# A change to a kernel

A Trainium2 kernel in raw Bass. Each change is traced through the code before it is run; then its result is given, and at the end why.

## The inputs

From the reference program:

~~~python
kernel_name = 'mk_gnn_ffn_d2_gnn_r8_9b8248'
~~~

The reference program's inputs, by name, type and shape:

~~~text
x: float32 [6250, 256]
src: int32 [100000]
dst: int32 [100000]
edge_attr_128: float32 [100000, 128]
L0_gnn_W: float32 [256, 8, 32]
L0_gnn_att_src: float32 [8, 32]
L0_gnn_att_dst: float32 [8, 32]
L0_gnn_bias: float32 [256]
L0_ffn_gamma: float32 [256]
L0_ffn_beta: float32 [256]
L0_ffn_Wr: float32 [256, 8]
L0_ffn_br: float32 [8]
L0_ffn_W1: float32 [8, 256, 512]
L0_ffn_b1: float32 [8, 512]
L0_ffn_W2: float32 [8, 512, 256]
L0_ffn_b2: float32 [8, 256]
L1_gnn_W_edge: float32 [128, 256]
L1_gnn_b_edge: float32 [256]
L1_gnn_W1: float32 [256, 256]
L1_gnn_b1: float32 [256]
L1_gnn_W2: float32 [256, 256]
L1_gnn_b2: float32 [256]
L1_gnn_eps: float32 []
L1_gnn_gamma: float32 [256]
L1_gnn_beta: float32 [256]
L1_ffn_router_w1: float32 [256, 128]
L1_ffn_router_b1: float32 [128]
L1_ffn_router_w2: float32 [128, 6]
L1_ffn_router_b2: float32 [6]
L1_ffn_expert_w1: float32 [6, 256, 256]
L1_ffn_expert_b1: float32 [6, 256]
L1_ffn_expert_w2: float32 [6, 256, 256]
L1_ffn_expert_b2: float32 [6, 256]
L1_ffn_expert_w3: float32 [6, 256, 256]
L1_ffn_expert_b3: float32 [6, 256]
~~~

## The kernel

This version passes the check below. Parts that the changes do not touch are left out, as marked.

~~~python
import concourse.bass as bass
from concourse import mybir
from contextlib import ExitStack
fp32 = mybir.dt.float32
bf16 = mybir.dt.bfloat16
i32 = mybir.dt.int32
i16 = mybir.dt.int16
u32 = mybir.dt.uint32
ALU = mybir.AluOpType
ACT = mybir.ActivationFunctionType
AX = mybir.AxisListType
P = 128
N = 6250
D = 256
KD = D // P
E = 100000
HEADS = 8
# ... lines 18 to 22 left out
NT = -(-N // P)
FULL_T = N // P
TAIL = N - FULL_T * P
CB = 8
EB = CB * P
NB = -(-E // EB)
NCH = NB * CB
LAST_E = E - (NB - 1) * EB
CQ = -(-NCH // P)
LAST_ROWS = NCH - (CQ - 1) * P
COUNT_AT, FURTHER_AT = 6, 12
BODIES_FIELD = 255
FIELD, FURTHER_FIELD = 63, (1 << 14) - 1
# ... lines 36 to 41 left out
EN = ET * P
PARTS = 3
# ... lines 44 to 49 stand in the diff
MSG = HEADS * HW
SC = 2 * CB
NS = NCH // SC
SLOTS = 4
PT = PARTS * 2 * HEADS
# ... lines 55 to 62 left out
def gather_semaphore(nc, mem, name):
    return mem.top.enter_context(nc.semaphore(name))
# ... lines 65 to 70 left out
    mem.used = []
def body_pairs(eng, mem, body):
    at = slice(body, body + 1) if isinstance(body, int) else bass.ds(body, 1)
    word = eng.value_load(mem.ranges[0:1, at])
    first = eng.snap((word & FIELD).with_bounds(min_val=0, max_val=NT - 1))
    count = eng.snap(((word >> COUNT_AT) & FIELD).with_bounds(min_val=1, max_val=NT))
# ... lines 77 to 84 stand in the diff
    out = []
    for word in words:
        first = eng.snap((word & FIELD).with_bounds(min_val=0, max_val=NT - 1))
        count = eng.snap(((word >> COUNT_AT) & FIELD).with_bounds(min_val=1, max_val=NT))
        further = eng.snap(((word >> FURTHER_AT) & FURTHER_FIELD).with_bounds(min_val=0, max_val=NB * (NT - 1)))
        out.append((first, count, further))
    return out
def phase_front(nc, mem, a):
    WN = MSG + HEADS
    XB, HB_ = 2, 2
    with ExitStack() as ctx:
        sb = lambda n, s, d=fp32: ctx.enter_context(nc.sbuf_tensor(f"fr_{n}", s, d))
        pb = lambda n, s: ctx.enter_context(nc.psum_tensor(f"fr_{n}", s, fp32))
        sem = lambda n: new_semaphore(nc, mem, ctx, f"fr_{n}")
# ... lines 99 to 106 left out
        any_falls, unsorted = sb("any_falls", [P, 1]), sb("unsorted", [1, 1])
        first_reset = sb("first_reset", [1, 1])
# ... lines 109 to 114 stand in the diff
        ends = sb("ends", [NS, 2, SC * P])
        any_end = sb("any_end", [NS, 2, SC])
# ... lines 117 to 132 left out
        made, zeroed, x_tail_in = sem("made"), sem("zeroed"), sem("x_tail_in")
        shortened = sem("shortened")
        x_in = [sem(f"x_in{n}") for n in range(NR)]
# ... lines 136 to 141 stand in the diff
        xs_ready, tr_done, xt_ready = sem("xs_ready"), sem("tr_done"), sem("xt_ready")
        h_done, h_taken, a_taken = sem("h_done"), sem("h_taken"), sem("a_taken")
        h_stored = [sem(f"h_stored{s}") for s in range(HB_)]
        block = ctx.enter_context(nc.Block(no_gpsimd_drain=True))
# ... lines 146 to 149 left out
        QUADS = [(of, q, min(4, CQ - q)) for of in range(2) for q in range(0, CQ, 4)]
# ... lines 151 to 176 left out
        def _(sp):
# ... lines 178 to 199 left out
            for w in range(2):
                sp.dma_start(mem.range_flat[w, :].rearrange("(q b) -> q b", b=BQ), mm_t[:, w, :]).then_inc(back, 16)
            sp.wait_ge(stored, 80)
            for w in range(2):
                sp.dma_start(ends[:, w, :], mem.reset_flat[w:w + NCH * P].rearrange("(k e) -> k e", k=NS)).then_inc(ends_in, 16)
# ... lines 205 to 210 stand in the diff
            sp.dma_start(mem.chain_flat[:, :], chain_rows[:, :, :, :].rearrange("k w h c -> k (w h c)")).then_inc(chain_out, 16)
            sp.dma_start(mem.flags_flat[:, :], flags[:, :]).then_inc(chain_out, 16)
# ... lines 213 to 220 left out
        def _(dve):
# ... lines 222 to 309 left out
            dve.wait_ge(tr, 1)
            for w, op in ((0, ALU.min), (1, ALU.max)):
# ... lines 312 to 320 stand in the diff
            norms(5)
            dve.wait_ge(ends_in, 32)
            v.tensor_reduce(any_end[:, :, :], ends[:, :, :].rearrange("k w (c e) -> k w c e", e=P), AX.X, ALU.min).then_inc(ends_step, 1)
            v.tensor_scalar(flags[:, 2:3], ends[:, 0, 0:1], 0.0, None, ALU.is_equal).then_inc(ends_step, 1)
# ... lines 325 to 335 left out
            for n, (of, q, nq) in enumerate(QUADS):
                w = min(nq * P, NCH - q * P)
                dve.wait_ge(tr, n + 2)
                v.tensor_copy((mem.src_idx, mem.dst_e)[of][:, q * P:q * P + w], ps_e[:, 0:w]).then_inc(ev, 1)
# ... lines 340 to 349 stand in the diff
            v.tensor_tensor_scan(so_far[:, :], counts[:, :], counts[:, :], 0.0, ALU.add, ALU.bypass).then_inc(step, 1)
            dve.wait_ge(step, 12)
            v.tensor_copy(packs[:, 1, :], plus_one[:, :]).then_inc(step, 1)
            v.tensor_tensor(packs[:, 2, :], so_far[:, :], counts[:, :], ALU.subtract).then_inc(step, 1)
            dve.wait_ge(step, 14)
            v.tensor_scalar(packs[:, 1, :], packs[:, 1, :], COUNT_AT, None, ALU.arith_shift_left).then_inc(step, 1)
            v.tensor_scalar(packs[:, 2, :], packs[:, 2, :], FURTHER_AT, None, ALU.arith_shift_left).then_inc(step, 1)
# ... lines 357 to 368 stand in the diff
            pe.wait_ge(made, 2)
# ... lines 370 to 475 left out
def tile_at(tensor, t, w=None):
    if isinstance(t, int):
        return tensor[:, t, :] if w is None else tensor[:, t, 0:w]
    ap = tensor[:, bass.ds(t, 1), :] if w is None else tensor[:, bass.ds(t, 1), 0:w]
    return ap.rearrange("p a f -> p (a f)")
# ... lines 481 to 487 stand in the diff
        do(2 * i + 1, 1, i)
    do(NB - 2, 0, NB // 2 - 1)
    do(NB - 1, 1, NB // 2 - 1)
def cols(tensor, at, n):
    return tensor[:, at:at + n] if isinstance(at, int) else tensor[:, bass.ds(at, n)]
# ... lines 493 to 500 left out
def phase_node_scores(nc, mem, msg, landed):
    with ExitStack() as ctx:
        sb = lambda n, s, d=fp32: ctx.enter_context(nc.sbuf_tensor(f"ns_{n}", s, d))
        sem = lambda n: new_semaphore(nc, mem, ctx, f"ns_{n}")
# ... lines 505 to 518 left out
        start, split, cleared = sem("start"), sem("split"), sem("cleared")
        ends_ready, ends_turned, ends_taken = sem("ends_ready"), sem("ends_turned"), sem("ends_taken")
        inside_ready, found, added = sem("inside_ready"), sem("found"), sem("added")
        spread_ready, turned, taken, step = sem("spread_ready"), sem("turned"), sem("taken"), sem("step")
# ... lines 523 to 531 left out
        def _(pool):
            for j in range(AHEAD):
# ... lines 534 to 549 stand in the diff
                    nc.vector.tensor_copy(ends[:, 1, :], cols(mem.dst_e, c, 1).to_broadcast([P, P])).then_inc(ends_ready, 1)
# ... lines 551 to 561 left out
                    nc.vector.tensor_copy(spread[:, :, :], a_src[:, :].unsqueeze(2).to_broadcast([P, HEADS, P]))\
# ... lines 563 to 570 stand in the diff
                        dve.wait_ge(step, q * STEPS + 1)
                        nc.vector.tensor_scalar(outside[:, :], inside[:, :], BIG, -BIG, ALU.mult, ALU.add).then_inc(step, 1)
# ... lines 573 to 585 left out
            nc.vector.scalar_tensor_tensor(limit, limit, NEG_SLOPE, limit, op0=ALU.mult, op1=ALU.max).then_inc(split, 1)
# ... lines 587 to 593 stand in the diff
                    nc.vector.tensor_tensor(rest[:, k, :, :], left, part, ALU.subtract).then_inc(split, 1)
# ... lines 595 to 597 left out
        def _(pe):
            def body(b):
# ... lines 600 to 614 left out
def phase_attention(nc, mem, acc, msg, landed):
    LEAD = 3
    with ExitStack() as ctx:
        sb = lambda n, s, d=fp32: ctx.enter_context(nc.sbuf_tensor(f"at_{n}", s, d))
        sem = lambda n: new_semaphore(nc, mem, ctx, f"at_{n}")
        member = [sb(f"member{k}", [P, CB, P]) for k in range(3)]
        first_t = sb("first_t", [P, 2, EB], bf16)
# ... lines 622 to 627 stand in the diff
        score, shift, above = sb("score", [P, HEADS, SC]), sb("shift", [P, HEADS, SC]), sb("above", [P, HEADS, SC])
# ... lines 629 to 631 left out
        early, fall, scale, scale_1 = (sb(n, [1, HEADS]) for n in ("early", "fall", "scale", "scale_1"))
        ps_a = ctx.enter_context(nc.psum_tensor("at_ps", [P, 3, 512], fp32))
        ps_s = ctx.enter_context(nc.psum_tensor("at_pss", [P, 2, 512], fp32))
        ps_t = ctx.enter_context(nc.psum_tensor("at_pst", [P, 512], fp32))
        ps_c = ctx.enter_context(nc.psum_tensor("at_psc", [P, 512], fp32))
        ps_r = ctx.enter_context(nc.psum_tensor("at_psr", [P, 512], fp32))
# ... lines 638 to 650 stand in the diff
        dst_in = [sem(f"dst_in{s}") for s in range(2)]
# ... lines 652 to 670 left out
        def has(n, k):
            return not isinstance(k, int) or k + n < NS
# ... lines 673 to 692 left out
        def _(pool):
            for k in range(NS):
                if k >= SLOTS:
                    pool.wait_ge(slot_read, k - SLOTS + 1)
                for j in range(AHEAD if k == 0 else 0, SC):
                    gather_rows(pool, mem, msg, landed, k, j)
# ... lines 699 to 727 stand in the diff
                                                  ps_s[:, p, 0:CB * PT].rearrange("p (c k h) -> p c h k", c=CB, k=PARTS),
# ... lines 729 to 773 left out
            def shift_scores(k, s, i):
# ... lines 775 to 778 left out
                nc.vector.tensor_tensor(shift[:, :, :], score[:, :, :], above[:, :, :], ALU.subtract).then_inc(shifted, 1)
# ... lines 780 to 789 stand in the diff
                nc.vector.tensor_tensor(part[:, :, 0:HD], part[:, :, 0:HD],
                                        part[:, :, HD:HW].to_broadcast([P, HC * HEADS, HD]), ALU.mult).then_inc(msg_done, 1)
            def rescale(k, pairs):
                first, _, further = pairs
                dve.wait_ge(scale_spread, k + 1)
                dve.wait_ge(first_out, 2 * k + 2)
                dve.wait_ge(more_out, further + 1)
# ... lines 797 to 814 stand in the diff
                dve.wait_ge(first_spread, 2 * k + 2)
                dve.wait_ge(more_spread, further + count)
# ... lines 817 to 825 left out
            def body(k, s, i):
                nxt = later(1, k, s, i)
# ... lines 828 to 844 stand in the diff
                rescale(k, pairs[0])
                weigh(k, s, 2)
                if has(1, k):
# ... lines 848 to 862 stand in the diff
            pe.wait_ge(made, 2)
            def spread_scores(k, pairs, free=None):
                pe.wait_ge(taken, k)
                if free is not None:
# ... lines 867 to 886 stand in the diff
                nc.tensor.transpose(turn, score[:, :, :].rearrange("p h c -> p (h c)"), mem.ident[:, :]).then_inc(turned, 1)
            def cross_chunks(k):
                pe.wait_ge(scanned, 4 * k + 2)
                nc.tensor.matmul(ps_c[0:1, 0:VW], run_f[:, P - 1:P], mem.perm[:, 0, :], start=True, stop=False, skip_group_check=True)
# ... lines 891 to 904 left out
            def spread_scale(k):
                pe.wait_ge(scale_ready, k + 1)
                pe.wait_ge(first_ready, 2 * k + 1)
                nc.tensor.matmul(ps_r[:, 0:HEADS], member[0][0:1, 0, :], scale_1[:, :], start=True, stop=True).then_inc(scale_spread, 1)
# ... lines 909 to 915 stand in the diff
                    pe.wait_ge(first_ready, 2 * k + p + 1)
                    pe.wait_ge(first_out, 2 * k + p + 1)
# ... lines 918 to 936 stand in the diff
            spread_scores(2, two_pairs(nc, pe, mem, 4))
# ... lines 938 to 940 left out
            def body(k, s, i):
# ... lines 942 to 945 left out
                pairs = two_pairs(nc, pe, mem, 2 * k)
                if has(1, k):
                    cross_chunks(k + 1)
                first_half(k, s, 0, 1)
                if has(1, k):
# ... lines 951 to 973 stand in the diff
            def scale_of(k):
                act.wait_ge(chained, CHAINED * k + 5)
                nc.scalar.activation(scale[:, :], fall[:, :], ACT.Exp).then_inc(scale_in, 1)
# ... lines 977 to 1005 stand in the diff
def phase_route(nc, mem, a, m, src):
    NE, BUFS = m.experts, 3
    with ExitStack() as ctx:
        sb = lambda n, s, d=fp32: ctx.enter_context(nc.sbuf_tensor(f"{m.name}r_{n}", s, d))
        pb = lambda n, s: ctx.enter_context(nc.psum_tensor(f"{m.name}r_{n}", s, fp32))
        sem = lambda n: new_semaphore(nc, mem, ctx, f"{m.name}r_{n}")
# ... lines 1012 to 1017 left out
        part = lambda n: sb(n, [P, RT, NE])
# ... lines 1019 to 1022 left out
        diff, ex, sums = sb("diff", [P, NT]), sb("ex", [P, NT]), sb("sums", [P, NT])
        pos = sb("pos", [P, NR, 2, RT], i32)
        before = sb("before", [P, P])
        chosen, so_far, keep = (sb(n, [P, NE, RT + 1]) for n in ("chosen", "so_far", "keep"))
        counts, groups_f, ends = sb("counts", [1, NE]), sb("groups_f", [1, NE]), sb("ends", [1, NE])
# ... lines 1028 to 1047 left out
        w_in, made, xs_ready, tr_done, xt_ready = sem("w_in"), sem("made"), sem("xs_ready"), sem("tr_done"), sem("xt_ready")
        rh_done, rh_ready, r_done, l_read = sem("rh_done"), sem("rh_ready"), sem("r_done"), sem("l_read")
        step, raised, softened, exp_in, exp_done = sem("step"), sem("raised"), sem("softened"), sem("exp_in"), sem("exp_done")
# ... lines 1051 to 1452 left out
        ins = nc.scalar.activation(xT[:, k, 0:w], ps_t[:, k, 0:w], ACT.Identity,
                                   bias=m.gb[:, 1, k:k + 1], scale=m.gb[:, 0, k:k + 1])
    return ins
def phase_experts(nc, mem, a, m):
    NE, LAYERS = m.experts, len(m.weights)
    HB, hiddens = m.HB, m.hiddens
    HPG = hiddens * HB
    with ExitStack() as ctx:
        sb = lambda n, s, d=fp32: ctx.enter_context(nc.sbuf_tensor(f"{m.name}e_{n}", s, d))
        pb = lambda n, s: ctx.enter_context(nc.psum_tensor(f"{m.name}e_{n}", s, fp32))
        sem = lambda n: new_semaphore(nc, mem, ctx, f"{m.name}e_{n}")
# ... lines 1464 to 1485 left out
        def groups(eng, do, start=None):
# ... lines 1487 to 1592 left out
def phase_combine(nc, mem, m, out=None):
# ... lines 1594 to 1598 left out
        sb = lambda n, s, d=fp32: ctx.enter_context(nc.sbuf_tensor(f"{m.name}c_{n}", s, d))
        sem = lambda n: new_semaphore(nc, mem, ctx, f"{m.name}c_{n}")
# ... lines 1601 to 1647 left out
        sb = lambda n, s: ctx.enter_context(nc.sbuf_tensor(f"cn_{n}", s, fp32))
        sem = lambda n: new_semaphore(nc, mem, ctx, f"cn_{n}")
# ... lines 1650 to 1755 left out
def sparse_moe(nc, mem, a, m, src, out=None):
    with ExitStack() as ctx:
        sb = lambda n, s, d=fp32: ctx.enter_context(nc.sbuf_tensor(f"{m.name}_{n}", s, d))
# ... lines 1759 to 1779 left out
def phase_edge_messages(nc, mem, a, acc):
    RING = 4
    with ExitStack() as ctx:
        sb = lambda n, s, d=fp32: ctx.enter_context(nc.sbuf_tensor(f"em_{n}", s, d))
        pb = lambda n, s: ctx.enter_context(nc.psum_tensor(f"em_{n}", s, fp32))
        sem = lambda n: new_semaphore(nc, mem, ctx, f"em_{n}")
        We = sb("We", [P, D])
        msg = sb("msg", [P, RING, CB, D])
        attr = sb("attr", [P, 2, CB, ED])
        attr_t = sb("attr_t", [P, 2, EB])
        member = [sb(f"member{k}", [P, CB, P]) for k in range(3)]
        ps_t = pb("pst", [P, 2, HC * P])
        ps_e = [pb(f"pse{s}", [P, HC, D]) for s in range(2)]
        ps_a = pb("psa", [P, 2, 512])
        cleared, w_in, part_in = sem("cleared"), sem("w_in"), sem("part_in")
        tr_done, at_ready, e_done = sem("tr_done"), sem("at_ready"), sem("e_done")
        add_done, relu_done = sem("add_done"), sem("relu_done")
        first_ready, more_ready = sem("first_ready"), sem("more_ready")
        summed, acc_done, slot_read = sem("summed"), sem("acc_done"), sem("slot_read")
# ... lines 1799 to 1801 left out
        def batches(eng, do):
            rounds = (NB - 3) // RING
            with eng.Fori(0, rounds) as i:
                for s in range(RING):
                    do(RING * i + s, s, i)
            for b in range(rounds * RING, NB):
                do(b, b % RING, b // RING)
        def is_further(r):
            return (r + (P // 2 - 2)) >> 6
# ... lines 1811 to 1828 left out
        def _(pool):
            for b in range(NB):
# ... lines 1831 to 1833 left out
                for j in range(CB):
                    c = b * CB + j
                    pool.indirect_dma_start(msg[:, s, j, :], None, mem.xn_table[:, :],
                                            bass.IndirectOffsetOnAxis(ap=mem.src_idx[:, c:c + 1].bitcast(u32), axis=0))\
                        .then_inc(landed[s], 16)
        @block.vector
        def _(dve):
# ... lines 1841 to 1854 stand in the diff
                    half = slice(h * HC, (h + 1) * HC)
# ... lines 1856 to 1880 stand in the diff
            pe.sem_inc(tr_done, 4)
            pe.sem_inc(e_done, 4)
            pe.sem_inc(summed, 1)
# ... lines 1884 to 1901 left out
            def products(bank, marks, s, b):
                for j in range(CB):
                    if bank == 0 and j % HC == 0:
                        pe.wait_ge(relu_done, 2 * b + (j // HC + 1))
                    ins = nc.tensor.matmul(ps_a[:, bank, 0:D], marks[:, j, :], msg[:, s, j, :], start=(j == 0), stop=(j == CB - 1))
                return ins
# ... lines 1908 to 1915 left out
            def body(b, s, i):
# ... lines 1917 to 1920 left out
                first, count, before, further = body_pairs(pe, mem, b)
# ... lines 1922 to 1949 left out
def hidden_of(acc, g, k, j=0, nt=None):
# ... lines 1951 to 1953 left out
def phase_node_hidden(nc, mem, a, acc, scale, shift):
    NQ = NG + 1
    with ExitStack() as ctx:
        sb = lambda n, s, d=fp32: ctx.enter_context(nc.sbuf_tensor(f"ml_{n}", s, d))
        pb = lambda n, s: ctx.enter_context(nc.psum_tensor(f"ml_{n}", s, fp32))
        sem = lambda n: new_semaphore(nc, mem, ctx, f"ml_{n}")
# ... lines 1960 to 1974 left out
        seen, step, rooted = sem("seen"), sem("step"), sem("rooted")
# ... lines 1976 to 2067 left out
        def _(act):
# ... lines 2069 to 2073 left out
            def first(g):
# ... lines 2075 to 2096 left out
def build(nc, a, out):
    mem = Mem()
    mem.NBP = CQ * BQ
    top = ExitStack()
    with top:
        sb = lambda n, s, d=fp32: top.enter_context(nc.sbuf_tensor(n, s, d))
        mem.x_sorted = nc.dram_tensor("x_sorted", [8 * REGION, XW], fp32, kind="Internal").ap()
        mem.y_table = nc.dram_tensor("y_table", [2 * NT * P + 2 * GN, D], fp32, kind="Internal").ap()
        mem.tick = top.enter_context(nc.semaphore("tick"))
        mem.used, mem.top = [], top
        dr = lambda n, s, d=fp32: nc.dram_tensor(n, s, d, kind="Internal").ap()
        mem.dst_flat, mem.reset_flat = dr("dst_flat", [NCH * P], i16), dr("reset_flat", [NCH * P + 1])
        mem.chain_flat, mem.flags_flat = dr("chain_flat", [NS, 2 * P]), dr("flags_flat", [NS, 3])
        mem.range_flat = dr("range_flat", [2, mem.NBP], i32)
        mem.h_table, mem.xn_table = dr("h_table", [NT * P, MSG]), dr("xn_table", [NT * P, D])
        mem.ident = sb("ident", [P, P])
        mem.perm = sb("perm", [P, 2, VW])
        mem.flags = sb("flags", [1, NS, 3])
        mem.iota_row = sb("iota_row", [P, P])
        mem.node_id = sb("node_id", [P, NT])
        mem.neg_base = sb("neg_base", [P, NT])
# ... lines 2118 to 2133 stand in the diff
            msg = mem.room[:, :].rearrange("p (s c f) -> p s c f", s=SLOTS, c=SC)
            landed = [gather_semaphore(nc, mem, "at_landed" + str(s)) for s in range(SLOTS)]
            phase_node_scores(nc, mem, msg, landed)
# ... lines 2137 to 2183 left out
~~~

## The check

Each version is built for the chip and then run in the instruction-level simulator with its race detector on. The run must end, and the outputs must be finite and agree with the reference within bounds. A version can fail by a data race, a semaphore race, a deadlock, NaN or inf, wrong values, a read of memory that it has not written, or a refusal by the build. The simulator fills memory that was never written with NaN and refuses most reads of bytes that still belong to an earlier tile. The race detector takes semaphore waits and drains, with what follows from them, as order. Queue order serves between TensorE's matmuls and transposes, except in the row-tile case below; on another engine it does not order a compute instruction's write after an earlier compute instruction's read, whatever the distance. It also counts as data races, when nothing orders them, two engines on one PSUM bank and 32-partition quadrant, reads included; two matmuls from different row tiles of one tiling mode into one bank and quadrant; and two Pool instructions in which different Q7 cores both read or both write the same 16 partitions, the cores being counted from each operand's start partition. A wait on an engine's compute instruction covers its earlier compute instructions. Most reads of SBUF or PSUM bytes last written under another tensor's name are refused, padding included.

## Change 1, to the kernel above

~~~diff
--- before.py
+++ after.py
@@ -44,6 +44,7 @@
 EN_BITS = EN.bit_length() - 1
 RT = 7
 NR = NT // RT
+NA = NT + 1
 XW = D + 2
 REGION = NT * P + GN
 HW = HD + 1
@@ -77,8 +78,6 @@
     further = eng.snap(((word >> FURTHER_AT) & FURTHER_FIELD).with_bounds(min_val=0, max_val=NB * (NT - 1)))
     before = eng.snap(further + body)
     return first, count, before, further
-def pairs_loop(eng, mem, body):
-    return body_pairs(eng, mem, body)[0:3]
 def two_pairs(nc, eng, mem, body):
     at = slice(body, body + 2) if isinstance(body, int) else bass.ds(body, 2)
     _, words = nc.values_load_multi_w_load_instructions(mem.ranges[0:1, at], engines=[eng.engine])
@@ -109,6 +108,10 @@
         row_min, row_max = sb("row_min", [P, CQ]), sb("row_max", [P, CQ])
         mm = sb("mm", [CQ, 2, BQ])
         mm_i, mm_t = sb("mm_i", [CQ, 2, BQ], i32), sb("mm_t", [CQ, 2, BQ], i32)
+        base_i, turn_i, past_i = (sb(n, [P, mem.NBP], i32) for n in ("base_i", "turn_i", "past_i"))
+        base_f, turn_f, past_f = (sb(n, [P, mem.NBP]) for n in ("base_f", "turn_f", "past_f"))
+        rel_i, low_i, dst_i = (sb(n, [P, NCH], i32) for n in ("rel_i", "low_i", "dst_i"))
+        first_f = sb("first_f", [1, mem.NBP], i32)
         flat, flat_f = sb("flat", [1, 2, mem.NBP], i32), sb("flat_f", [1, 2, mem.NBP])
         counts, plus_one, so_far = (sb(n, [1, mem.NBP]) for n in ("counts", "plus_one", "so_far"))
         packs = sb("packs", [1, 3, mem.NBP], i32)
@@ -136,6 +139,7 @@
         filled, loaded, step, next_step = sem("filled"), sem("loaded"), sem("step"), sem("next_step")
         tr, tr_falls, ev = sem("tr"), sem("tr_falls"), sem("ev")
         stored, back, ends_in, ends_step = sem("stored"), sem("back"), sem("ends_in"), sem("ends_step")
+        windowed = sem("windowed")
         chain_out, flags_in = sem("chain_out"), sem("flags_in")
         w_in, prods, w_ready = sem("w_in"), sem("prods"), sem("w_ready")
         line, var_ready, rooted, normed = sem("line"), sem("var_ready"), sem("rooted"), sem("normed")
@@ -205,6 +209,7 @@
             store(2)
             sp.wait_ge(back, 32)
             sp.dma_start(flat[:, :, :], mem.range_flat[:, :].unsqueeze(0)).then_inc(back, 16)
+            sp.dma_start(base_i[:, :], mem.range_flat[0, :].partition_broadcast(P)).then_inc(back, 16)
             store(3)
             store(4)
             sp.wait_ge(ends_step, 9)
@@ -312,9 +317,10 @@
                 ins = v.tensor_reduce(mm[:, w, :], ps_m[0:CQ, w, :].rearrange("q (b c) -> q b c", c=CB), AX.X, op)
             ins.then_inc(ev, 1)
             dve.wait_ge(ev, 1)
-            v.tensor_copy(mm_i[:, :, :], mm[:, :, :]).then_inc(step, 1)
+            v.tensor_copy(mm_t[:, 0, :], mm[:, 0, :])
+            v.tensor_tensor(mm_i[:, 1, :], mm[:, 1, :], mm[:, 0, :], ALU.subtract).then_inc(step, 1)
             dve.wait_ge(step, 7)
-            v.tensor_scalar(mm_t[:, :, :], mm_i[:, :, :], 7, None, ALU.arith_shift_right).then_inc(step, 1)
+            v.tensor_scalar(mm_t[:, 1, :], mm_i[:, 1, :], 7, None, ALU.arith_shift_right).then_inc(step, 1)
             v.tensor_scalar(in_order[:, :], unsorted[:, :], -1.0, 1.0, ALU.mult, ALU.add).then_inc(next_step, 1)
             take(2)
             rows(5)
@@ -340,10 +346,33 @@
                 if n == 0:
                     norms(6)
                     take(4)
-            dve.wait_ge(back, 48)
-            v.tensor_copy(flat_f[:, :, :], flat[:, :, :]).then_inc(step, 1)
-            dve.wait_ge(step, 9)
-            v.tensor_tensor(counts[:, :], flat_f[:, 1, :], flat_f[:, 0, :], ALU.subtract).then_inc(step, 1)
+            dve.wait_ge(back, 64)
+            dve.wait_ge(ev, 1 + len(QUADS))
+            dve.wait_ge(made, 11)
+            p_col = mem.node_id[:, 0:1]
+            batches = lambda t: t[:, :].rearrange("p (b c) -> p b c", c=CB)
+            v.tensor_copy(base_f[:, :], base_i[:, :]).then_inc(windowed, 1)
+            v.tensor_scalar(past_i[:, :], base_i[:, :], P - 1, None, ALU.bitwise_and).then_inc(windowed, 1)
+            v.tensor_copy(dst_i[:, :], mem.dst_e[:, :]).then_inc(windowed, 1)
+            v.tensor_copy(counts[:, :], flat[:, 1, :]).then_inc(step, 1)
+            v.tensor_scalar(first_f[:, :], flat[:, 0, :], 7, None, ALU.arith_shift_right).then_inc(step, 1)
+            dve.wait_ge(windowed, 3)
+            v.tensor_tensor(batches(rel_i), batches(mem.dst_e), base_f[:, 0:NB].unsqueeze(2).to_broadcast([P, NB, CB]),
+                            ALU.subtract).then_inc(windowed, 1)
+            v.tensor_scalar(turn_i[:, :], base_f[:, :], -1.0, p_col, ALU.mult, ALU.add).then_inc(windowed, 1)
+            v.tensor_copy(past_f[:, :], past_i[:, :]).then_inc(windowed, 1)
+            v.tensor_scalar(dst_i[:, :], dst_i[:, :], P - 1, None, ALU.bitwise_and).then_inc(windowed, 1)
+            dve.wait_ge(windowed, 7)
+            v.tensor_scalar(turn_i[:, :], turn_i[:, :], P - 1, None, ALU.bitwise_and).then_inc(windowed, 1)
+            v.tensor_scalar(low_i[:, :], rel_i[:, :], P - 1, None, ALU.bitwise_and).then_inc(windowed, 1)
+            v.tensor_scalar(mem.in_next[:, :], past_f[:, 0:NB], p_col, None, ALU.is_gt).then_inc(windowed, 1)
+            v.tensor_scalar(mem.in_first[:, :], past_f[:, 0:NB], p_col, None, ALU.is_le).then_inc(windowed, 1)
+            dve.wait_ge(windowed, 11)
+            v.tensor_copy(turn_f[:, :], turn_i[:, :]).then_inc(windowed, 1)
+            v.tensor_tensor(rel_i[:, :], rel_i[:, :], low_i[:, :], ALU.subtract).then_inc(windowed, 1)
+            dve.wait_ge(windowed, 13)
+            v.tensor_tensor(mem.node_of[:, :], turn_f[:, 0:NB], base_f[:, 0:NB], ALU.add).then_inc(windowed, 1)
+            v.tensor_tensor(mem.key_e[:, :], rel_i[:, :], dst_i[:, :], ALU.add).then_inc(windowed, 1)
             dve.wait_ge(step, 10)
             v.tensor_scalar(plus_one[:, :], counts[:, :], 1.0, None, ALU.add).then_inc(step, 1)
             dve.wait_ge(step, 11)
@@ -357,12 +386,13 @@
             dve.wait_ge(step, 16)
             v.tensor_tensor(packs[:, 0, :], packs[:, 1, :], packs[:, 2, :], ALU.bitwise_or).then_inc(step, 1)
             dve.wait_ge(step, 17)
-            v.tensor_tensor(mem.ranges[:, :], packs[:, 0, :], flat[:, 0, :], ALU.bitwise_or).then_inc(step, 1)
+            v.tensor_tensor(mem.ranges[:, :], packs[:, 0, :], first_f[:, :], ALU.bitwise_or).then_inc(step, 1)
             dve.wait_ge(flags_in, 16)
             v.tensor_scalar(mem.flags[:, :, 2], mem.flags[:, :, 2], in_order[:, 0:1], None, ALU.mult).then_inc(ends_step, 1)
             for n in range(5, NR):
                 take(n)
             dve.wait_ge(step, 18)
+            dve.wait_ge(windowed, 15)
             dve.wait_ge(ends_step, 10)
         @block.tensor
         def _(pe):
@@ -481,7 +511,7 @@
 def col(tensor, t):
     return tensor[:, t:t + 1] if isinstance(t, int) else tensor[:, bass.ds(t, 1)]
 def tile_of(first, r):
-    return (first + r).with_bounds(min_val=0, max_val=NT - 1)
+    return (first + r).with_bounds(min_val=0, max_val=NA - 1)
 def bodies(eng, do):
     with eng.Fori(0, NB // 2 - 1) as i:
         do(2 * i, 0, i)
@@ -534,16 +564,17 @@
                 gather_rows(pool, mem, msg, landed, 0, j)
         @block.scalar
         def _(act):
-            for t in range(0, NT, RT):
-                nc.scalar.activation(mem.acc[:, t:t + RT, :].rearrange("p t f -> p (t f)"),
-                                     mem.zeros[:, 0:1].to_broadcast([P, RT * MSG]), ACT.Copy).then_inc(cleared, 1)
-            act.wait_ge(cleared, NR)
+            for t in range(0, NA, RT):
+                n = min(RT, NA - t)
+                nc.scalar.activation(mem.acc[:, t:t + n, :].rearrange("p t f -> p (t f)"),
+                                     mem.zeros[:, 0:1].to_broadcast([P, n * MSG]), ACT.Copy).then_inc(cleared, 1)
+            act.wait_ge(cleared, NR + 1)
         @block.vector
         def _(dve):
             nc.vector.memset(best_src[:, :, :], -BIG).then_inc(start, 1)
-            dve.wait_ge(start, 1)
+            nc.vector.memset(mem.parts[:, NT, :], 0.0).then_inc(start, 1)
+            dve.wait_ge(start, 2)
             def body(b):
-                first, count, before = pairs_loop(dve, mem, b)
                 for j in range(CB):
                     c = b * CB + j
                     nc.vector.tensor_copy(ends[:, 0, :], cols(mem.src_idx, c, 1).to_broadcast([P, P])).then_inc(ends_ready, 1)
@@ -563,8 +594,8 @@
                         .then_inc(spread_ready, 1)
                     dve.wait_ge(turned, c + 1)
                     nc.vector.tensor_copy(rows[:, :, :].rearrange("p r e -> p (r e)"), ps[:, :]).then_inc(taken, 1)
-                    with dve.Fori(0, count) as r:
-                        q, t = before * CB + count * j + r, tile_of(first, r)
+                    with dve.Fori(0, NT) as t:
+                        q = c * NT + t
                         dve.wait_ge(taken, c + 1)
                         nc.vector.tensor_scalar(inside[:, :], end_rows[:, 1, :], col(mem.node_id, t), None,
                                                 ALU.is_equal).then_inc(step, 1)
@@ -587,7 +618,7 @@
             dve.wait_ge(split, 3)
             left = both[:, :, :]
             for k in range(PARTS):
-                part = mem.parts[:, :, k * 2 * HEADS:(k + 1) * 2 * HEADS]
+                part = mem.parts[:, 0:NT, k * 2 * HEADS:(k + 1) * 2 * HEADS]
                 nc.vector.tensor_copy(part, left).then_inc(split, 1)
                 dve.wait_ge(split, 2 * k + 4)
                 if k < PARTS - 1:
@@ -622,6 +653,8 @@
         more_t = sb("more_t", [P, EB], bf16)
         dst_row = sb("dst_row", [P, 2, EB], i16)
         zeros = sb("zeros", [P, P], bf16)
+        first_parts = sb("first_parts", [P, 2, 2, PT], bf16)
+        more_parts = sb("more_parts", [P, 2, PT], bf16)
         resets = sb("resets", [P, 2, 2, P])
         chain_reset = sb("chain_reset", [1, 2, 2 * P])
         of_dst = sb("of_dst", [P, 2, SC, 2 * HEADS])
@@ -638,13 +671,13 @@
         made, taken = sem("made"), sem("taken")
         first_marked, first_spread = sem("first_marked"), sem("first_spread")
         more_marked, more_spread = sem("more_marked"), sem("more_spread")
+        first_cut, more_cut = sem("first_cut"), sem("more_cut")
         scored, turned, scanned, crossed = sem("scored"), sem("turned"), sem("scanned"), sem("crossed")
         chained, carried, carry_in, turned_back = sem("chained"), sem("carried"), sem("carry_in"), sem("turned_back")
         shifted, weighted, msg_done = sem("shifted"), sem("weighted"), sem("msg_done")
         scale_in, scale_ready, scale_spread, rescaled = sem("scale_in"), sem("scale_ready"), sem("scale_spread"), sem("rescaled")
-        first_ready, first_read, first_summed, first_out = \
-            sem("first_ready"), sem("first_read"), sem("first_summed"), sem("first_out")
-        more_ready, more_read, more_summed, more_out = sem("more_ready"), sem("more_read"), sem("more_summed"), sem("more_out")
+        first_ready, first_summed, first_out = sem("first_ready"), sem("first_summed"), sem("first_out")
+        more_ready, more_summed, more_out = sem("more_ready"), sem("more_summed"), sem("more_out")
         slot_read = sem("slot_read")
         reset_in = [sem(f"reset_in{s}") for s in range(2)]
         chain_in = [sem(f"chain_in{s}") for s in range(2)]
@@ -699,29 +732,30 @@
         @block.vector
         def _(dve):
             dve.sem_inc(more_spread, 1)
-            dve.sem_inc(first_read, 2)
-            dve.sem_inc(more_read, 1)
+            dve.sem_inc(first_summed, 2)
+            dve.sem_inc(first_out, 2)
+            dve.sem_inc(more_out, 1)
             nc.vector.memset(zeros[:, :], 0.0).then_inc(made, 1)
             nc.vector.memset(bound[:, :, :], -BIG).then_inc(made, 1)
             dve.wait_ge(made, 2)
-            def mark(dst, b, t):
+            def mark(dst, b, r):
                 return nc.vector.scalar_tensor_tensor(dst[:, :, :], mem.iota_row[:, :].unsqueeze(1).to_broadcast([P, CB, P]),
-                                                      col(mem.neg_base, t),
-                                                      cols(mem.dst_e, b * CB, CB).unsqueeze(2).to_broadcast([P, CB, P]),
+                                                      col(mem.neg_base, r),
+                                                      cols(mem.key_e, b * CB, CB).unsqueeze(2).to_broadcast([P, CB, P]),
                                                       op0=ALU.subtract, op1=ALU.is_equal)
-            def mark_t(k, p, first):
+            def mark_t(k, p):
                 dve.wait_ge(dst_in[p], 16 * k + 16)
                 if not isinstance(k, int) or k > 0:
                     dve.wait_ge(first_spread, 2 * k + (p - 1))
-                nc.vector.tensor_scalar(first_t[:, p, :], dst_row[:, p, :], col(mem.node_id, first), None,
+                nc.vector.tensor_scalar(first_t[:, p, :], dst_row[:, p, :], col(mem.node_of, 2 * k + p), None,
                                         ALU.is_equal).then_inc(first_marked, 1)
-            def mark_more_t(p, pair):
-                first, count, further = pair
+            def mark_more_t(k, p, pair):
+                _, count, further = pair
                 with dve.If(count > 1):
                     with dve.Fori(1, count) as r:
                         dve.wait_ge(more_spread, further + r)
-                        nc.vector.tensor_scalar(more_t[:, :], dst_row[:, p, :],
-                                                col(mem.node_id, tile_of(first, r)), None, ALU.is_equal).then_inc(more_marked, 1)
+                        nc.vector.tensor_scalar(more_t[:, :], dst_row[:, p, :], col(mem.neg_base, r), col(mem.node_of, 2 * k + p),
+                                                ALU.add, ALU.is_equal).then_inc(more_marked, 1)
             def take_spread(k, s):
                 for p in range(2):
                     ins = nc.vector.tensor_reduce(of_dst[:, s % 2, p * CB:(p + 1) * CB, :],
@@ -780,10 +814,23 @@
             def scale_less_one(k):
                 dve.wait_ge(scale_in, k + 1)
                 nc.vector.tensor_scalar(scale_1[:, :], scale[:, :], 1.0, None, ALU.subtract).then_inc(scale_ready, 1)
-            def mark_first(k, p, first):
+            def mark_first(k, p):
                 b = 2 * k + p
-                dve.wait_ge(first_read, b + 1)
-                mark(member[p], b, first).then_inc(first_ready, 1)
+                dve.wait_ge(first_summed, b + 1)
+                mark(member[p], b, 0).then_inc(first_ready, 1)
+            def add_rows(bank, k, p, t):
+                b = 2 * k + p
+                nc.vector.scalar_tensor_tensor(tile_at(acc, t), ps_a[:, bank, 0:MSG], col(mem.in_first, b), tile_at(acc, t),
+                                               op0=ALU.mult, op1=ALU.add)
+                after = (t + 1).with_bounds(min_val=0, max_val=NA - 1)
+                return nc.vector.scalar_tensor_tensor(tile_at(acc, after), ps_a[:, bank, 0:MSG], col(mem.in_next, b),
+                                                      tile_at(acc, after), op0=ALU.mult, op1=ALU.add)
+            def add_first(k, p, pairs):
+                dve.wait_ge(first_out, 2 * k + p + 2)
+                dve.wait_ge(first_summed, 2 * k + p + 3)
+                if p == 0:
+                    dve.wait_ge(rescaled, k + 1)
+                add_rows(p, k, p, pairs[0]).then_inc(first_out, 1)
             def weigh(k, s, quarter):
                 dve.wait_ge(weighted, k + 1)
                 part = msg[:, s, quarter * HC:(quarter + 1) * HC, :].rearrange("p c (h w) -> p (c h) w", w=HW)
@@ -797,18 +844,21 @@
                 of_tile = tile_at(acc, first).rearrange("p (h w) -> p h w", w=HW)
                 nc.vector.scalar_tensor_tensor(of_tile, ps_r[:, 0:HEADS].unsqueeze(2).to_broadcast([P, HEADS, HW]), 1.0, of_tile,
                                                op0=ALU.add, op1=ALU.mult).then_inc(rescaled, 1)
-            def mark_further(k, p, pairs):
+            def further_windows(k, p, pairs):
                 first, count, further = pairs
                 with dve.If(count > 1):
                     with dve.Fori(1, count) as r:
-                        dve.wait_ge(more_read, further + r)
-                        mark(member[2], 2 * k + p, tile_of(first, r)).then_inc(more_ready, 1)
+                        dve.wait_ge(first_out, 2 * k + 4)
+                        dve.wait_ge(more_out, further + r)
+                        mark(member[2], 2 * k + p, r).then_inc(more_ready, 1)
+                        dve.wait_ge(more_summed, further + r)
+                        add_rows(2, k, p, tile_of(first, r)).then_inc(more_out, 1)
             def mark_step(k):
                 pairs = two_pairs(nc, dve, mem, 2 * k)
                 for p in range(2):
-                    mark_t(k, p, pairs[p][0])
+                    mark_t(k, p)
                 for p in range(2):
-                    mark_more_t(p, pairs[p])
+                    mark_more_t(k, p, pairs[p])
                 return pairs[1]
             for k in range(2):
                 _, count, further = mark_step(k)
@@ -828,17 +878,17 @@
                 pairs = two_pairs(nc, dve, mem, 2 * k)
                 if has(1, k):
                     scores(*nxt)
-                mark_first(k, 0, pairs[0][0])
+                mark_first(k, 0)
                 weigh(k, s, 0)
                 if has(1, k):
                     scan_chunks(*nxt)
                 if has(2, k):
                     take_spread(k + 2, (s + 2) % SLOTS)
-                mark_first(k, 1, pairs[1][0])
+                mark_first(k, 1)
                 weigh(k, s, 1)
                 if has(LEAD, k):
                     ahead = two_pairs(nc, dve, mem, 2 * k + 2 * LEAD)
-                    mark_t(k + LEAD, 0, ahead[0][0])
+                    mark_t(k + LEAD, 0)
                 if has(1, k):
                     scan_step(*nxt)
                     carry_over(*nxt)
@@ -848,15 +898,17 @@
                     scan_edges(*nxt)
                 weigh(k, s, 3)
                 if has(LEAD, k):
-                    mark_t(k + LEAD, 1, ahead[1][0])
+                    mark_t(k + LEAD, 1)
                 if has(1, k):
                     shift_scores(*nxt)
                     scale_less_one(k + 1)
-                mark_further(k, 0, pairs[0])
-                mark_further(k, 1, pairs[1])
+                add_first(k, 0, pairs[0])
+                add_first(k, 1, pairs[1])
+                further_windows(k, 0, pairs[0])
+                further_windows(k, 1, pairs[1])
                 if has(LEAD, k):
-                    mark_more_t(0, ahead[0])
-                    mark_more_t(1, ahead[1])
+                    mark_more_t(k + LEAD, 0, ahead[0])
+                    mark_more_t(k + LEAD, 1, ahead[1])
             steps(dve, body)
         @block.tensor
         def _(pe):
@@ -867,20 +919,24 @@
                     nc.tensor.matmul(ps_s[:, 0, 0:HEADS], zeros[:, :], zeros[:, 0:HEADS],
                                      start=True, stop=True, skip_group_check=True).then_inc(free, 1)
                 for p in range(2):
+                    pe.wait_ge(first_cut, 2 * k + (p + 1))
                     pe.wait_ge(first_marked, 2 * k + (p + 1))
                     for j in range(CB):
-                        ins = nc.tensor.matmul(ps_s[:, p, j * PT:(j + 1) * PT], first_t[:, p, j * P:(j + 1) * P],
-                                               tile_at(mem.parts, pairs[p][0]), start=(j == 0), stop=True, skip_group_check=True)
+                        for w in range(2):
+                            ins = nc.tensor.matmul(ps_s[:, p, j * PT:(j + 1) * PT], first_t[:, p, j * P:(j + 1) * P],
+                                                   first_parts[:, p, w, :], start=(j == 0 and w == 0), stop=True,
+                                                   skip_group_check=True)
                     ins.then_inc(first_spread, 1)
                 for p in range(2):
-                    first, count, further = pairs[p]
+                    _, count, further = pairs[p]
                     with pe.If(count > 1):
                         with pe.Fori(1, count) as r:
+                            pe.wait_ge(more_cut, further + r)
                             pe.wait_ge(more_marked, further + r)
                             for j in range(CB):
-                                ins = nc.tensor.matmul(ps_s[:, p, j * PT:(j + 1) * PT], more_t[:, j * P:(j + 1) * P],
-                                                       tile_at(mem.parts, tile_of(first, r)), start=False, stop=True,
-                                                       skip_group_check=True)
+                                for w in range(2):
+                                    ins = nc.tensor.matmul(ps_s[:, p, j * PT:(j + 1) * PT], more_t[:, j * P:(j + 1) * P],
+                                                           more_parts[:, w, :], start=False, stop=True, skip_group_check=True)
                             ins.then_inc(more_spread, 1)
             def turn_scores(k):
                 pe.wait_ge(scored, 2 * k + 2)
@@ -909,7 +965,7 @@
             def products(which, k, s, p, half):
                 for j in range(half * HC, (half + 1) * HC):
                     c = p * CB + j
-                    ins = nc.tensor.matmul(ps_a[:, which, 0:MSG], member[which][:, j, :], msg[:, s, c, :], start=(j == 0), stop=False)
+                    ins = nc.tensor.matmul(ps_a[:, which, 0:MSG], member[which][:, j, :], msg[:, s, c, :], start=(j == 0), stop=(j == CB - 1))
                 return ins
             def first_half(k, s, p, half):
                 if half == 0:
@@ -918,19 +974,14 @@
                 pe.wait_ge(msg_done, 4 * k + 2 * p + half + 1)
                 ins = products(p, k, s, p, half)
                 if half == 1:
-                    ins.then_inc(first_read, 1)
-            def add_so_far(which, t):
-                return nc.tensor.matmul(ps_a[:, which, 0:MSG], mem.ident[:, :], tile_at(acc, t), start=False, stop=True)
-            def further_tiles(k, s, p, pairs):
-                first, count, further = pairs
+                    ins.then_inc(first_summed, 1)
+            def further_windows(k, s, p, pairs):
+                _, count, further = pairs
                 with pe.If(count > 1):
                     with pe.Fori(1, count) as r:
                         pe.wait_ge(more_ready, further + r)
-                        pe.wait_ge(more_out, further + r)
                         products(2, k, s, p, 0)
-                        products(2, k, s, p, 1).then_inc(more_read, 1)
-                        pe.wait_ge(first_out, 2 * k + 4)
-                        add_so_far(2, tile_of(first, r)).then_inc(more_summed, 1)
+                        products(2, k, s, p, 1).then_inc(more_summed, 1)
             for k in range(2):
                 spread_scores(k, two_pairs(nc, pe, mem, 2 * k))
             turn_scores(0)
@@ -951,23 +1002,34 @@
                     carry_columns(k + 1)
                 if has(LEAD, k):
                     ahead = two_pairs(nc, pe, mem, 2 * k + 2 * LEAD)
-                pe.wait_ge(rescaled, k + 1)
-                add_so_far(0, pairs[0][0]).then_inc(first_summed, 1)
                 first_half(k, s, 1, 0)
                 if has(1, k):
                     turn_max(k + 1)
                 first_half(k, s, 1, 1)
-                pe.wait_ge(first_out, 2 * k + 3)
-                add_so_far(1, pairs[1][0]).then_inc(first_summed, 1)
-                further_tiles(k, s, 0, pairs[0])
-                further_tiles(k, s, 1, pairs[1])
+                further_windows(k, s, 0, pairs[0])
+                further_windows(k, s, 1, pairs[1])
                 if has(LEAD, k):
                     spread_scores(k + LEAD, ahead, slot_read)
             steps(pe, body)
         @block.scalar
         def _(act):
-            act.sem_inc(first_out, 2)
-            act.sem_inc(more_out, 1)
+            def cut(out, tile, k, p):
+                b = 2 * k + p
+                nc.scalar.activation(out[:, 0, :], tile_at(mem.parts, tile), ACT.Copy, scale=col(mem.in_first, b))
+                return nc.scalar.activation(out[:, 1, :], tile_at(mem.parts, (tile + 1).with_bounds(min_val=0, max_val=NA - 1)),
+                                            ACT.Copy, scale=col(mem.in_next, b))
+            def cut_first(k, pairs):
+                for p in range(2):
+                    if not isinstance(k, int) or k > 0:
+                        act.wait_ge(first_spread, 2 * k + (p - 1))
+                    cut(first_parts[:, p, :, :], pairs[p][0], k, p).then_inc(first_cut, 1)
+            def cut_further(k, pairs):
+                for p in range(2):
+                    first, count, further = pairs[p]
+                    with act.If(count > 1):
+                        with act.Fori(1, count) as r:
+                            act.wait_ge(more_spread, further + r)
+                            cut(more_parts, tile_of(first, r), k, p).then_inc(more_cut, 1)
             def take_carry(k):
                 act.wait_ge(carried, k + 1)
                 nc.scalar.activation(carry_col[:, :], ps_t[:, 2 * P:2 * P + 2], ACT.Copy).then_inc(carry_in, 1)
@@ -977,29 +1039,25 @@
             def weights(k, s):
                 act.wait_ge(shifted, 2 * k + 2)
                 nc.scalar.activation(weight_col(s), shift[:, :, :], ACT.Exp).then_inc(weighted, 1)
-            def copy_first(k, p, t):
-                act.wait_ge(first_summed, 2 * k + p + 1)
-                nc.scalar.activation(tile_at(acc, t), ps_a[:, p, 0:MSG], ACT.Copy).then_inc(first_out, 1)
-            def copy_further(k, pairs):
-                first, count, further = pairs
-                with act.If(count > 1):
-                    with act.Fori(1, count) as r:
-                        act.wait_ge(more_summed, further + r)
-                        nc.scalar.activation(tile_at(acc, tile_of(first, r)), ps_a[:, 2, 0:MSG], ACT.Copy).then_inc(more_out, 1)
+            for k in range(LEAD):
+                pairs = two_pairs(nc, act, mem, 2 * k)
+                cut_first(k, pairs)
+                cut_further(k, pairs)
             take_carry(0)
             scale_of(0)
             weights(0, 0)
             def body(k, s, i):
-                pairs = two_pairs(nc, act, mem, 2 * k)
+                if has(LEAD, k):
+                    ahead = two_pairs(nc, act, mem, 2 * k + 2 * LEAD)
                 if has(1, k):
                     take_carry(k + 1)
                     scale_of(k + 1)
-                copy_first(k, 0, pairs[0][0])
+                if has(LEAD, k):
+                    cut_first(k + LEAD, ahead)
                 if has(1, k):
                     weights(k + 1, (s + 1) % SLOTS)
-                copy_first(k, 1, pairs[1][0])
-                copy_further(k, pairs[0])
-                copy_further(k, pairs[1])
+                if has(LEAD, k):
+                    cut_further(k + LEAD, ahead)
             steps(act, body)
 class Moe:
     pass
@@ -1841,14 +1899,13 @@
             dve.sem_inc(acc_done, 1)
             nc.vector.memset(acc[:, :, 0:D], 0.0).then_inc(cleared, 1)
             dve.wait_ge(cleared, 1)
-            def mark(dst, b, t):
+            def mark(dst, b, r):
                 return nc.vector.scalar_tensor_tensor(dst[:, :, :], mem.iota_row[:, :].unsqueeze(1).to_broadcast([P, CB, P]),
-                                                      col(mem.neg_base, t),
-                                                      cols(mem.dst_e, b * CB, CB).unsqueeze(2).to_broadcast([P, CB, P]),
+                                                      col(mem.neg_base, r),
+                                                      cols(mem.key_e, b * CB, CB).unsqueeze(2).to_broadcast([P, CB, P]),
                                                       op0=ALU.subtract, op1=ALU.is_equal)
             def mark_first(b, s):
-                first, _, _ = pairs_loop(dve, mem, b)
-                mark(member[s % 2], b, first).then_inc(first_ready, 1)
+                mark(member[s % 2], b, 0).then_inc(first_ready, 1)
             def add(b, s, i):
                 dve.wait_ge(landed[s], 16 * CB * (i + 1))
                 for h in range(2):
@@ -1856,25 +1913,28 @@
                     dve.wait_ge(e_done, 2 * b + (h + 5))
                     nc.vector.tensor_tensor(msg[:, s, half, :], ps_e[h][:, :, :], msg[:, s, half, :], ALU.add)\
                         .then_inc(add_done, 1)
-            def accumulate(q, t, bank):
+            def accumulate(q, b, t, bank):
                 dve.wait_ge(acc_done, q + 1)
                 dve.wait_ge(summed, q + 2)
-                nc.vector.tensor_tensor(tile_at(acc, t, D), ps_a[:, bass.ds(bank, 1), 0:D].rearrange("p a f -> p (a f)"),
-                                        tile_at(acc, t, D), ALU.add).then_inc(acc_done, 1)
-            first, _, _ = pairs_loop(dve, mem, 0)
-            mark(member[0], 0, first).then_inc(first_ready, 1)
+                sums = ps_a[:, bass.ds(bank, 1), 0:D].rearrange("p a f -> p (a f)")
+                after = (t + 1).with_bounds(min_val=0, max_val=NA - 1)
+                nc.vector.scalar_tensor_tensor(tile_at(acc, t, D), sums, col(mem.in_first, b), tile_at(acc, t, D),
+                                               op0=ALU.mult, op1=ALU.add)
+                nc.vector.scalar_tensor_tensor(tile_at(acc, after, D), sums, col(mem.in_next, b), tile_at(acc, after, D),
+                                               op0=ALU.mult, op1=ALU.add).then_inc(acc_done, 1)
+            mark_first(0, 0)
             add(0, 0, 0)
             def body(b, s, i):
                 first, count, before, further = body_pairs(dve, mem, b)
                 with dve.If(count > 1):
                     with dve.Fori(1, count) as r:
                         dve.wait_ge(summed, before + r + is_further(r))
-                        mark(member[2], b, tile_of(first, r)).then_inc(more_ready, 1)
-                        accumulate(before + (r - 1), tile_of(first, r - 1), is_further(r).with_bounds(min_val=0, max_val=1))
+                        mark(member[2], b, r).then_inc(more_ready, 1)
+                        accumulate(before + (r - 1), b, tile_of(first, r - 1), is_further(r).with_bounds(min_val=0, max_val=1))
                 if last_plus(1, b):
                     add(b + 1, (s + 1) % RING, i + (s + 1) // RING)
                     mark_first(b + 1, s + 1)
-                accumulate(before + (count - 1), tile_of(first, count - 1), is_further(count).with_bounds(min_val=0, max_val=1))
+                accumulate(before + (count - 1), b, tile_of(first, count - 1), is_further(count).with_bounds(min_val=0, max_val=1))
             batches(dve, body)
         @block.tensor
         def _(pe):
@@ -2118,16 +2178,17 @@
         mem.ones = sb("ones", [P, P])
         mem.zeros = sb("zeros", [P, P])
         mem.src_idx = sb("src_idx", [P, NCH], i32)
-        mem.dst_e = sb("dst_e", [P, NCH])
+        mem.dst_e, mem.key_e = sb("dst_e", [P, NCH]), sb("key_e", [P, NCH])
+        mem.node_of, mem.in_first, mem.in_next = sb("node_of", [P, NB]), sb("in_first", [P, NB]), sb("in_next", [P, NB])
         mem.general_steps = sb("general_steps", [1, 1], i32)
         mem.ranges = sb("ranges", [1, mem.NBP], i32)
         mem.mean, mem.rstd = sb("mean", [P, NT]), sb("rstd", [P, NT])
         mem.room = sb("room", [P, SLOTS * SC * MSG])
         mem.X = mem.room[:, 0:NT * D].rearrange("p (t f) -> p t f", f=D)
         mem.spare = mem.room[:, NT * D:]
-        acc = mem.acc = sb("acc", [P, NT, MSG])
+        acc = mem.acc = sb("acc", [P, NA, MSG])
         with ExitStack() as inner:
-            mem.parts = inner.enter_context(nc.sbuf_tensor("parts", [P, NT, PT], bf16))
+            mem.parts = inner.enter_context(nc.sbuf_tensor("parts", [P, NA, PT], bf16))
             early = inner.enter_context(ExitStack())
             mem.a_node = early.enter_context(nc.sbuf_tensor("a_node", [P, NT, 2 * HEADS], fp32))
             phase_front(nc, mem, a)
~~~

### Trace

1. Hunks in order.
 - Constants: `NA = NT + 1` = 50. `pairs_loop` is removed.
 - Front: new tiles `base_i`…`first_f`, semaphore `windowed`, one more DMA on `back`. `mm_t` now holds min and (max-min)>>7. A window computation writes `mem.key_e`, `node_of`, `in_first`, `in_next`.
 - Node scores: `acc` is cleared over NA tiles, `parts[:, NT, :]` is zeroed, and the loop runs over all NT tiles.
 - Attention: ACT cuts `first_parts`/`more_parts`. PE uses two matmuls per chunk into `ps_s`. DVE, not PE+ACT, adds `ps_a` into `acc`. `first_read`/`more_read` are gone.
 - Edge messages: windowed marks, and two masked adds.
 - Build: the new tiles, and `acc` and `parts` at NA.

2. Window arithmetic. Take base = 200 and dst = 260. `past` = 72, rel = 60, low = 60, so key = 0 + (260&127) = 4. Column 4 is marked at r=0. 4 < 72 gives `in_next` = 1, tile first+1 = 2, and 2*128+4 = 260. For dst = 200, the key is 72, `in_first` = 1, tile 1. For dst = 340, rel = 140, low = 12, key = 128+84 = 212. The printed comparison needs n - neg_base[r] = 212. The former tile marking with the same expression on `dst_e` makes neg_base[r] = -128r, so r=1, n=84, tile 2, and 2*128+84 = 340. Right.

3. The transposed side: `node_of` = ((p-base)&127)+base. At p=4: (-196)&127 = 60, so node 260. A two's complement AND gives the wanted residue. `mark_more_t` tests dst-128r against that. The two pointer scalars are both fp32, and the Trainium skill's page on DVE scalar operands requires that they share a dtype.

4. Does the upper tile leave the buffer? The last window starts at base+128(count-1) ≤ max, and max lies in the tiles up to 48. first+count-1 is therefore at most 48 and the tile after it 49 = NA-1. `parts` tile 49 is zeroed by the memset and `acc` tile 49 is cleared: range(0,50,7) has 8 trips, matching `act.wait_ge(cleared, NR + 1)`. The last trip has n=1. Closed.

5. Front counters. `back`: 32 from two stores, 16 `flat`, 16 `base_i` = 64, which is the wait, so both loads are complete. NCH=784, CQ=7, so QUADS has 4 entries and `ev` reaches 5. `step`: the pair of `mm` instructions gives 7, the shift 8, `counts` 9, `first_f` 10, matching the next wait. `made, 11` depends on increments in left-out lines, so its total cannot be checked here.

6. `windowed`: three increments, wait 3; four, wait 7 (`rel_i`, `turn_i`, `past_f`, `dst_i`); four, wait 11; two, wait 13; two, final wait 15. Every reader sits behind a wait covering its writer: `low_i` reads `rel_i` after 7, the in-place `rel_i` subtract comes after 11, and `key_e` after 13. `first_f` is read after step 17. The Trainium skill's vector page warns that the DRAIN does not protect a same-engine read-after-write; the waits do here. The mm pair writes disjoint places, and the shift reads `mm_i` after step 7. Integers stay below 2^24.

7. `first_summed` starts at 2. Marks for b=0,1 wait 1,2. b=2 waits 3, the end of the products of b=0. `add_first` waits 2k+p+3: 3 and 4 at k=0, 5 and 6 at k=1. `first_out` starts at 2. PE for b=2 waits 3, satisfied only after DVE has read bank 0. The last step, k=48, waits 99 and 100, matched by 98 products plus 2. PE's next write to a bank is thus ordered after DVE's read.

8. Is `acc` read-modify-write ordered? `add_first(k,0)` waits first_out 2k+2 and `rescaled` k+1; p=1 waits 2k+3. `further_windows` waits 2k+4, then `more_out` further+r. `more_out` starts at 1, so the first window passes and the second needs 2. The two adds inside `add_rows` touch tiles t and t+1, and the increment on the second covers the first. `rescale` waits first_out 2k+2 and more_out further+1. Closed.

9. Bank 2 and `member[2]`: mark waits `more_out`, PE waits `more_ready`, DVE waits `more_summed` further+r, then adds. With further=0, r=1: 1, 1, 1. One window is in flight. `products` now ends its group with stop at j=7.

10. Removed PE wait on `rescaled`: does the next `spread_scale` overwrite `ps_r` under DVE's read? It waits scale_ready k+2, made by `scale_less_one(k+1)`, issued after `rescale(k)` on DVE. A wait on a compute instruction covers its engine's earlier compute instructions. `scale_1` is protected by DVE's `scale_spread` wait in rescale. For the rescaled row itself: in sorted order the first edge has dst = base, whose partition equals past, so it is in `first`; tile `first` is right. Out of order, the flag is multiplied by `in_order`; its use is left out.

11. ACT cuts. `first_parts[p]` rewrite for step k waits first_spread 2k+p-1, which is step k-1's batch p done. `more_parts` waits more_spread further+r with initial 1. Can PE's increment meet the first wait? PE first needs `more_cut` 1, which follows ACT's wait, so no. Among the chunk matmuls into `ps_s`, start is set only at j=0,w=0. For j=1,w=0 the bits are clear and it overwrites; w=1 accumulates, as the Trainium skill's PSUM page states. Masks 0/1 keep bf16 exact.

12. Deadlock in the prologue: ACT runs `cut_further(2)` before `take_carry(0)`. With two further windows it needs PE's `spread_scores(2)`, which stands right after `turn_scores(0)` and before the loop's carries. That needs `taken` 2 and DVE's marks for step 2, which PE order already forced before any carry. In the steady loop, `cut_first(k+3)` needs step k+2's spread, issued at the end of PE body k-1. `cut_further(k+3)` comes after `weights(k+1)`, so DVE is never starved. PE reaches `further_windows(k)` after halves needing only `msg_done` 4k+4, issued before DVE's `add_first`. No cycle.

13. Edge messages: `accumulate` waits acc_done q+1 and summed q+2. Its increment is on the second add. The memset covers `acc[:, :, 0:D]` with tile 49. Banks still follow `is_further`. One PSUM tensor input each, legal.

14. Space: attention adds 576 bytes; persistent growth is 3136+1176+1056+96 bytes; front adds 2688+9408+448 bytes. The total cannot be formed from the printed lines. ACT Copy with a [P,1] scale: the Trainium skill's ScalarE pages give scale as a per-partition pointer for every table function, so the operand is taken as legal.

15. No fault was found. The riskiest new access is DVE's read-modify-write of two neighbouring `acc` tiles per batch; `dve.wait_ge(first_out, 2 * k + p + 2)` with the `first_summed` wait and, for p=0, the `rescaled` wait closes it. Left over are `made, 11`, space, and hidden users of `acc`'s tile axis. The forecast is a pass.

Verdict before the run: it passes the check (chance of passing: 80 in 100).

### Result

The version passed the check. It also gave the right result on a Trainium2 chip.

## Why change 1 passed

A near version failed with a data race:

~~~text
RaceCondition: Single-core race (core 0)
READ(dst_e) without proper synchronization with prior op WRITE(dst_e) which is DVE instruction #172, but this READ is only synchronized with DVE instructions through #171.
Prior Instruction I-363 : DVE TensorCopy wait:S[fr_tr]>=5 out=[dt.float32@dst_e_set+512:[[784, 128], [1, 272]]] in=[dt.float32@fr_pse_set:[[512, 128], [1, 272]]]  update:S[fr_ev]++1
Current Instruction I-367 : DVE TensorCopy out=[dt.int32@fr_dst_i_set:[[784, 128], [1, 784]]] in=[dt.float32@dst_e_set:[[784, 128], [1, 784]]]  update:S[fr_windowed]++1
~~~

From that version to this one:

~~~diff
--- before.py
+++ after.py
@@ -348,4 +348,6 @@
                     take(4)
             dve.wait_ge(back, 64)
+            dve.wait_ge(ev, 1 + len(QUADS))
+            dve.wait_ge(made, 11)
             p_col = mem.node_id[:, 0:1]
             batches = lambda t: t[:, :].rearrange("p (b c) -> p b c", c=CB)
@@ -731,4 +733,5 @@
         def _(dve):
             dve.sem_inc(more_spread, 1)
+            dve.sem_inc(first_summed, 2)
             dve.sem_inc(first_out, 2)
             dve.sem_inc(more_out, 1)
@@ -814,6 +817,5 @@
             def mark_first(k, p):
                 b = 2 * k + p
-                if not isinstance(k, int) or k > 0:
-                    dve.wait_ge(first_summed, 2 * k + (p - 1))
+                dve.wait_ge(first_summed, b + 1)
                 mark(member[p], b, 0).then_inc(first_ready, 1)
             def add_rows(bank, k, p, t):
@@ -826,5 +828,5 @@
             def add_first(k, p, pairs):
                 dve.wait_ge(first_out, 2 * k + p + 2)
-                dve.wait_ge(first_summed, 2 * k + p + 1)
+                dve.wait_ge(first_summed, 2 * k + p + 3)
                 if p == 0:
                     dve.wait_ge(rescaled, k + 1)
~~~

The place that could most easily have broken is the first read of `mem.dst_e` in the new window block: `v.tensor_copy(dst_i[:, :], mem.dst_e[:, :])`. The `QUADS` loop writes `dst_e` just before it on the same DVE queue, and each copy ends in `.then_inc(ev, 1)`. `dve.wait_ge(back, 64)` waits for DMAs that the sync engine issued without having waited for those copies, so it does not cover them.

`dve.wait_ge(ev, 1 + len(QUADS))` does. With CQ = 7 there are 4 entries, and one earlier increment comes from the min/max reduce, so the wait is for 5, the increment of the last copy.

The near version lacked this wait. Its message names the last copy, I-363: it waits `S[fr_tr]>=5`, which is n = 3, and writes 272 columns at offset 512. The reader, I-367, is the `dst_i` copy over all 784 columns, ordered only through DVE #171 while the write is #172.

The rule comes from the message. The Trainium skill's VectorE page agrees: the DRAIN does not make a same-engine read-after-write safe, and measurements there show a copy reading a stale tail.

The same wait covers the later `rel_i` read of `dst_e`. The added `dve.wait_ge(made, 11)` likely covers `mem.node_id` for `p_col`; its increments are left out and the message does not speak of it.

The trace in hindsight. The forecast was right. Step 5 came nearest to the deciding line: it counted `ev` to 5, but never tied that wait to the `dst_e` read. Step 6 claimed that every reader is covered, which holds, yet its examples omit `dst_e`. Step 15 named the `acc` adds as the riskiest access instead.

Step 12 is false in "halves needing only `msg_done` 4k+4": `first_half` also waits `first_ready` 2k+p+1 and `first_out` 2k+p+1. Both are met by DVE work issued earlier, so the absence of a cycle stands.

Step 2's `neg_base` value was inferred, and steps 5, 14 and 15 left `made, 11`, the space and hidden users of `acc` open. The pass settles these for this build and input.

To carry over. When a change adds reads of a tile that the same VectorE queue has just written, find what covers the last writer: a wait on its own increment or on a later compute instruction's, directly or through another engine's waits, or an explicit drain; a wait on a DMA semaphore beside it does not cover a write that the DMA's issuer had not waited for.
